# Rebalancing the x and weight low-part splits between the Vector engine and GpSimd, reordering rounding steps, and starting part of the last output projection early

A Trainium2 kernel in raw Bass, reviewed for correctness before it was run.

## The reference

~~~python
import numpy as np
import jax
import jax.numpy as jnp
def _softmax(x, axis=-1):
    return jax.nn.softmax(x, axis=axis)
def _gelu(x):
    return jax.nn.gelu(x, approximate=True)
def _silu(x):
    return jax.nn.silu(x)
def _sigmoid(x):
    return jax.nn.sigmoid(x)
def _layernorm(x, axis=-1, eps=1e-05):
    m = jnp.mean(x, axis=axis, keepdims=True)
    v = jnp.var(x, axis=axis, keepdims=True)
    return (x - m) / jnp.sqrt(v + eps)
def _scatter_add(tgt, idx, src, axis=0):
    return tgt.at[idx].add(src)
def _segment_sum(src, seg, n):
    return jax.ops.segment_sum(src, seg, n)
kernel_name = 'mk_seq_postln_d1_jaxref_r4_f3922a'
def setup_inputs(seed: int=0):
    np.random.seed(seed)
    _w = jnp.asarray
    def _L0_attn_setup():
        import jax, jax.numpy as jnp
        import numpy as np
        B, SEQ, EMBED, HEADS = (1, 1024, 1024, 16)
        HEAD_DIM = EMBED // HEADS
        ROT = 64
        MASKED_BIAS = -1000000000.0
        def _rotate_every_two(x):
            x1 = x[..., ::2]
            x2 = x[..., 1::2]
            return jnp.stack((-x2, x1), axis=-1).reshape(x.shape)
        def _apply_rope(x, sin, cos):
            sin = jnp.repeat(sin, 2, axis=-1)[None, :, None, :]
            cos = jnp.repeat(cos, 2, axis=-1)[None, :, None, :]
            return x * cos + _rotate_every_two(x) * sin
        key = jax.random.key(seed)
        ks = jax.random.split(key, 5)
        s = 0.02
        return {'hidden_states': jax.random.normal(ks[0], (B, SEQ, EMBED), jnp.float32), 'w_q': jax.random.normal(ks[1], (EMBED, EMBED), jnp.float32) * s, 'w_k': jax.random.normal(ks[2], (EMBED, EMBED), jnp.float32) * s, 'w_v': jax.random.normal(ks[3], (EMBED, EMBED), jnp.float32) * s, 'w_out': jax.random.normal(ks[4], (EMBED, EMBED), jnp.float32) * s}
    _L0_attn_in = _L0_attn_setup()
    def _L0_ffn_setup():
        import jax, jax.numpy as jnp
        import numpy as np
        key = jax.random.key(seed)
        k1, k2, k3 = jax.random.split(key, 3)
        B, S, D_in, D_out = (4, 512, 1024, 1024)
        x = jax.random.normal(k1, (B, S, D_in), dtype=jnp.float32)
        weight = jax.random.randint(k2, (D_out, D_in), -32, 32, dtype=jnp.int32).astype(jnp.int8)
        scales = (jax.random.uniform(k3, (D_out,), dtype=jnp.float32) * 0.002 + 0.0005).astype(jnp.float16)
        return {'x': x, 'weight': weight, 'scales': scales}
    _L0_ffn_in = _L0_ffn_setup()
    _d = {'L0_attn_hidden_states': _L0_attn_in['hidden_states'], 'L0_attn_w_q': _L0_attn_in['w_q'], 'L0_attn_w_k': _L0_attn_in['w_k'], 'L0_attn_w_v': _L0_attn_in['w_v'], 'L0_attn_w_out': _L0_attn_in['w_out'], 'L0_ffn_weight': _L0_ffn_in['weight'], 'L0_ffn_scales': _L0_ffn_in['scales']}
    _x0 = _d['L0_attn_hidden_states']
    _d['L0_attn_hidden_states'] = jax.random.normal(jax.random.fold_in(jax.random.key(seed), 1), (4, 512, 1024), dtype=_x0.dtype)
    del _x0
    return _d
def reference(L0_attn_hidden_states, L0_attn_w_q, L0_attn_w_k, L0_attn_w_v, L0_attn_w_out, L0_ffn_weight, L0_ffn_scales):
    def _L0_attn_ref(hidden_states, w_q, w_k, w_v, w_out):
        import jax, jax.numpy as jnp
        import numpy as np
        B, SEQ, EMBED, HEADS = (1, 1024, 1024, 16)
        HEAD_DIM = EMBED // HEADS
        ROT = 64
        MASKED_BIAS = -1000000000.0
        def _rotate_every_two(x):
            x1 = x[..., ::2]
            x2 = x[..., 1::2]
            return jnp.stack((-x2, x1), axis=-1).reshape(x.shape)
        def _apply_rope(x, sin, cos):
            sin = jnp.repeat(sin, 2, axis=-1)[None, :, None, :]
            cos = jnp.repeat(cos, 2, axis=-1)[None, :, None, :]
            return x * cos + _rotate_every_two(x) * sin
        Bt, S, E = hidden_states.shape
        q = (hidden_states @ w_q.T).reshape(Bt, S, HEADS, HEAD_DIM)
        k = (hidden_states @ w_k.T).reshape(Bt, S, HEADS, HEAD_DIM)
        v = (hidden_states @ w_v.T).reshape(Bt, S, HEADS, HEAD_DIM)
        inv_freq = 1.0 / 10000.0 ** (jnp.arange(0, ROT, 2, dtype=jnp.float32) / ROT)
        sinusoid = jnp.arange(S, dtype=jnp.float32)[:, None] * inv_freq[None, :]
        sin, cos = (jnp.sin(sinusoid), jnp.cos(sinusoid))
        q = jnp.concatenate([_apply_rope(q[..., :ROT], sin, cos), q[..., ROT:]], axis=-1)
        k = jnp.concatenate([_apply_rope(k[..., :ROT], sin, cos), k[..., ROT:]], axis=-1)
        q = q.transpose(0, 2, 1, 3).astype(jnp.float32)
        k = k.transpose(0, 2, 1, 3).astype(jnp.float32)
        v = v.transpose(0, 2, 1, 3)
        scores = jnp.einsum('bhqd,bhkd->bhqk', q, k)
        causal = jnp.tril(jnp.ones((S, S), dtype=bool))[None, None]
        scores = jnp.where(causal, scores, MASKED_BIAS)
        scores = scores / jnp.sqrt(jnp.float32(HEAD_DIM))
        attn = jax.nn.softmax(scores, axis=-1).astype(v.dtype)
        out = jnp.einsum('bhqk,bhkd->bhqd', attn, v)
        out = out.transpose(0, 2, 1, 3).reshape(Bt, S, E)
        return out @ w_out.T
    def _L0_ffn_ref(x, weight, scales):
        import jax, jax.numpy as jnp
        import numpy as np
        w_dequant = weight.astype(jnp.float32) * scales.astype(jnp.float32)[:, None]
        return jnp.einsum('bsi,oi->bso', x, w_dequant)
    x = L0_attn_hidden_states
    x = _layernorm(x + _L0_attn_ref(x, L0_attn_w_q, L0_attn_w_k, L0_attn_w_v, L0_attn_w_out), axis=-1)
    x = _layernorm(x + _L0_ffn_ref(x, L0_ffn_weight, L0_ffn_scales), axis=-1)
    return x
_drawn_inputs = setup_inputs
def setup_inputs(seed=0):
    import zlib
    import numpy as np
    out = dict(_drawn_inputs(seed))
    spreads = {}
    factors = {}
    for name, (base, spread) in spreads.items():
        noise = np.random.default_rng([zlib.crc32(name.encode()), seed]).standard_normal(out[name].shape)
        drawn = base * np.exp(spread * noise) if base else spread * noise
        out[name] = jnp.asarray(drawn.astype(out[name].dtype))
    for name, factor in factors.items():
        out[name] = (out[name] * factor).astype(out[name].dtype)
    return out
~~~

## The kernel before

This version passed the check below.

Parts that the change does not touch are left out, as marked.

~~~python
from contextlib import ExitStack
import concourse.bass as bass
from concourse import mybir
F32 = mybir.dt.float32
F32R = mybir.dt.float32r
F16 = mybir.dt.float16
I8 = mybir.dt.int8
I32 = mybir.dt.int32
ACT = mybir.ActivationFunctionType
ALU = mybir.AluOpType
P = 128
BATCHES, SEQ, EMBED = 4, 512, 1024
HEADS, HEAD_DIM = 16, 64
GROUPS = 4
GROUP_HEADS = HEADS // GROUPS
TOK_TILES = SEQ // P
E_TILES = EMBED // P
TASKS = TOK_TILES * GROUP_HEADS
UNIT = 1024
G_UNITS, WO_UNITS, W8_UNITS, X_UNITS = 6, 8, 8, 4
HALF = EMBED // 2
SCALE = float(HEAD_DIM) ** -0.5
MASKED = -1.0e30
EPS = 1e-05
QKU, VU = 4, 2
ROUNDS = 2 * (2 + 4)
PAIRS = TASKS // 2
UNITS = TASKS // 4
STEPS = TASKS + 4
def layer_program(nc, x_units, x_rows, w_units, w8_units, scales, cos_table, sin_table, out):
    ctx = ExitStack()
    with ctx:
        def sb(name, shape, dt=F32):
            return ctx.enter_context(nc.sbuf_tensor(name, shape, dt))
        def pb(name):
            return ctx.enter_context(nc.psum_tensor(name, [P, 512], F32))
        def sem(name):
            return ctx.enter_context(nc.semaphore(name))
# ... lines 39 to 82 left out
        y_loaded = [sem(f"y_loaded{t}") for t in range(TOK_TILES)]
        stored = [sem(f"stored{t}") for t in range(TOK_TILES)]
        swapped = [sem(f"swapped{i}") for i in range(2)]
        tables_loaded = sem("tables_loaded")
        w8_loaded = sem("w8_loaded")
        consts_ready = sem("consts_ready")
        consts_step = sem("consts_step")
        scale_ready = sem("scale_ready")
        w_hi_ready, w_ready = sem("w_hi_ready"), sem("w_ready")
        x_hi_ready, x_ready, x_used = sem("x_hi_ready"), sem("x_ready"), sem("x_used")
        qk_done, v_done = sem("qk_done"), sem("v_done")
        qk_evacuated = sem("qk_evacuated")
        sin_mul, cos_mul, roped = sem("sin_mul"), sem("cos_mul"), sem("roped")
        qk_hi_ready, q_ready, k_ready = sem("qk_hi_ready"), sem("q_ready"), sem("k_ready")
        v_hi_ready, v_ready = sem("v_hi_ready"), sem("v_ready")
        s_done, max_done, exp_done = sem("s_done"), sem("max_done"), sem("exp_done")
        t_done, pt_hi_ready, pt_ready = sem("t_done"), sem("pt_hi_ready"), sem("pt_ready")
        rec_done, norm_done = sem("rec_done"), sem("norm_done")
        pv_done, o_part_ready, o_sum_done = sem("pv_done"), sem("o_part_ready"), sem("o_sum_done")
# ... lines 102 to 114 left out
        def unit_tiles(w):
            return slice(2, 4) if w < UNITS // 2 else slice(0, 2)
        def v_parts(tiles, part):
            blocks = v_sb[:, tiles, :, :].rearrange("p t (a j) (c d) -> p (t a) (j c) d", j=2, c=2)
            return blocks[:, :, 0:4:3, :] if part == "hi" else blocks[:, :, 1:3, :]
        def head_rows(j):
            return slice(j * HEAD_DIM, (j + 1) * HEAD_DIM), slice(j * 2 * P, (j + 1) * 2 * P)
        def g_pos(m, tails):
            return m * G_UNITS + tails * WO_UNITS
        def wo_pos(groups, b):
            return groups * G_UNITS + b * WO_UNITS
        G_SLOT = [0, 1, 0, 1, 2, 3]
        SPLIT_STEP = {2: 4, 3: 7, 4: 8, 5: 11}
        AHEAD_STEP = {0: 13, 1: 16}
        ROUND_STEP = {12: [(0, 0), (0, 1)], 14: [(1, 0)], 15: [(1, 1)], 17: [(2, 0), (2, 1)], 18: [(3, 0), (3, 1)]}
        W8_ORDER = [0, 4, 1, 5, 2, 3, 6, 7]
        def program(body, tail, prologue, eng):
            prologue()
            with eng.Fori(0, BATCHES - 1) as b:
                with eng.Fori(0, GROUPS - 2) as g:
                    body(b, g, ahead="group")
                body(b, GROUPS - 2, ahead="group", last_x=True)
                body(b, GROUPS - 1, ahead="wo", new_x=True)
                tail(b, b * GROUPS + (GROUPS + 1))
# ... lines 139 to 145 left out
        def _(sp):
            def load_w(row, pos, unit, wait=True):
                i = unit % 2
                if wait:
                    sp.wait_ge(w_ready, pos - 1)
                sp.wait_ge(consts_ready, 1)
                sp.dma_start(w_raw[i][:, :], w_units[row, :, :]).then_inc(w_loaded[i], 16)
            def load_x(b, x):
                sp.dma_start(y[x][:, :], x_units[b * X_UNITS + x, :, :]).then_inc(x_loaded[x], 16)
            def swap_qk(m, u):
                sp.wait_ge(qk_evacuated, m * QKU + (u + 1))
                for q in range(4):
                    sp.dma_start(qk_swap[u % 2][32 * q:32 * q + 32, :],
# ... lines 159 to 176 left out
            def load_rows(b, t):
                sp.dma_start(y[t][:, :], x_rows[b * TOK_TILES + t, :, :]).then_inc(y_loaded[t], 16)
            def prologue():
                g0 = (GROUPS - 1) * G_UNITS
                sp.dma_start(w_raw[0][:, :], w_units[g0, :, :]).then_inc(w_loaded[0], 16)
                for x in range(3):
                    load_x(0, x)
                sp.dma_start(w_raw[1][:, :], w_units[g0 + 1, :, :]).then_inc(w_loaded[1], 16)
                load_x(0, 3)
                sp.dma_start(cos_sb[:, :], cos_table).then_inc(tables_loaded, 16)
                sp.dma_start(sin_sb[:, :], sin_table).then_inc(tables_loaded, 16)
                sp.dma_start(scale_raw, scales.partition_broadcast(P)).then_inc(tables_loaded, 16)
                loads(GROUPS - 1, 0, 0, "first")
                sp.wait_ge(x_ready, X_UNITS)
            def body(b, g, ahead, fill=True, new_x=False, last_x=False):
                n = b * GROUPS + g
                m, tails = n + 1, b
                if last_x:
                    for x in range(X_UNITS):
                        load_x(b + 1, x)
                if fill:
                    loads(g, m, tails, ahead)
                if ahead == "wo":
                    for t in range(TOK_TILES):
                        load_rows(b, t)
            def tail(b, groups):
                for w in range(2, WO_UNITS):
                    if w == 4:
                        sp.wait_ge(q_ready, groups * GROUP_HEADS)
                        sp.wait_ge(consts_ready, 1)
                        sp.wait_ge(k_ready, groups * GROUP_HEADS)
                        sp.wait_ge(consts_ready, 1)
                        for i in range(QKU):
                            sp.dma_start(w8_words[i], w8_units[i, :, :]).then_inc(w8_loaded, 16)
                    load_w(GROUPS * G_UNITS + w, wo_pos(groups, b) + w, w)
                if groups is not BATCHES * GROUPS:
                    for k in range(2):
                        load_w(k, wo_pos(groups, b) + WO_UNITS + k, k)
                for t in range(TOK_TILES):
                    sp.wait_ge(z_done, b * TOK_TILES + (t + 1))
                    sp.wait_ge(consts_ready, 1)
                    sp.dma_start(out[b * TOK_TILES + t, :, :], y[t][:, :]).then_inc(stored[t], 16)
            program(body, tail, prologue, sp)
            for t in range(TOK_TILES):
                sp.wait_ge(stored[t], BATCHES * 16)
        @block.gpsimd
        def _(pool):
            def split_lo(pos, loads, unit, slot):
                pool.wait_ge(w_hi_ready, pos + 1)
                nc.gpsimd.tensor_tensor(w_lo[slot][:, :], w_raw[unit % 2][:, :], f32(w_hi[slot][:, :]),
                                        ALU.subtract).then_inc(w_ready, 1)
            def rotate(m, u):
                pool.wait_ge(swapped[u % 2], (m * 2 + u // 2 + 1) * 64)
                if isinstance(m, int) and m == 0 and u == 0:
                    pool.wait_ge(tables_loaded, 48)
                nc.gpsimd.tensor_tensor(qk_swap[u % 2][:, :], qk_swap[u % 2][:, :], sin_sb[:, :],
                                        ALU.mult).then_inc(sin_mul, 1)
                nc.gpsimd.tensor_tensor(qk_raw[u][:, :], qk_raw[u][:, :], cos_sb[:, :], ALU.mult)\
                    .then_inc(cos_mul, 1)
                pool.wait_ge(sin_mul, m * QKU + (u + 1))
                pool.wait_ge(cos_mul, m * QKU + (u + 1))
                nc.gpsimd.tensor_tensor(qk_raw[u][:, :], qk_raw[u][:, :], qk_swap[u % 2][:, :], ALU.add)\
                    .then_inc(roped, 1)
            def x_low(b, x):
                pool.wait_ge(x_hi_ready, b * X_UNITS + (x + 1))
                nc.gpsimd.tensor_tensor(x_lo[:, 2 * x:2 * x + 2, :],
                                        y[x][:, :].rearrange("p (e s) -> p e s", e=2),
                                        f32(x_hi[:, 2 * x:2 * x + 2, :]), ALU.subtract).then_inc(x_ready, 1)
            def group(b, m, tails, ahead_m, ahead, last_x):
                for s in range(STEPS + 2):
                    for k, at in SPLIT_STEP.items():
                        if at == s and m is not None:
                            split_lo(g_pos(m, tails) + k, None, k, G_SLOT[k])
                    for k, at in AHEAD_STEP.items():
                        if at == s and ahead:
                            split_lo(g_pos(ahead_m, tails) + k, None, k, k)
                    if s >= 6 and s % 3 == 0 and (s - 6) // 3 < QKU and m is not None:
                        rotate(m, (s - 6) // 3)
                    if last_x and s >= 18:
                        x_low(b + 1, s - 18)
            def prologue():
                nc.gpsimd.memset(mask[:, :], 0.0).then_inc(consts_step, 1)
                nc.gpsimd.memset(ident[:, :], 0.0).then_inc(consts_step, 1)
                nc.gpsimd.memset(minus_half[:, :], -0.5).then_inc(consts_step, 1)
                pool.wait_ge(consts_step, 3)
                nc.gpsimd.affine_select(out=mask[:, SEQ - P:SEQ], in_=mask[:, SEQ - P:SEQ],
                                        compare_op=ALU.is_ge, fill=MASKED, base=0, pattern=[[-1, P]],
                                        channel_multiplier=1).then_inc(consts_step, 1)
                nc.gpsimd.affine_select(out=ident[:, :], in_=ident[:, :], compare_op=ALU.not_equal, fill=1.0,
                                        base=0, pattern=[[-1, P]], channel_multiplier=1).then_inc(consts_step, 1)
                pool.wait_ge(consts_step, 5)
                nc.gpsimd.memset(turn[:, :], 0.0).then_inc(consts_ready, 1)
                for k in range(2):
                    split_lo(k, None, k, k)
                group(0, 0, 0, 1, "group", False)
            def body(b, g, ahead, fill=True, new_x=False, last_x=False):
                n = b * GROUPS + g
                group(b, n + 1 if fill else None, b, n + 2, ahead, last_x)
            def tail(b, groups):
                for w in range(2, WO_UNITS):
                    split_lo(wo_pos(groups, b) + w, None, w, w % 4)
                def rsqrt(which, t):
                    pool.wait_ge(ve_done, b * 8 + (4 * which + t + 1))
                    nc.gpsimd.tensor_tensor(rstd[:, t:t + 1], var_eps[:, t:t + 1], minus_half[:, :],
                                            ALU.pow).then_inc(rstd_ready, 1)
# ... lines 282 to 285 left out
                if groups is not BATCHES * GROUPS:
                    for k in range(2):
                        pool.wait_ge(w8_free, b * 3 + (k + 1))
                        split_lo(wo_pos(groups, b) + WO_UNITS + k, None, k, k)
                rsqrt(1, TOK_TILES - 1)
                if groups is not BATCHES * GROUPS:
                    for t in range(TOK_TILES):
                        pool.wait_ge(stored[t], b * 16 + 16)
            program(body, tail, prologue, pool)
        @block.scalar
        def _(act):
            def copy(dst, src):
                return nc.scalar.activation(dst, src, ACT.Copy)
            def split_hi(loads, unit, slot):
                act.wait_ge(w_loaded[unit % 2], (loads + 1) * 16)
                copy(w_hi[slot][:, :], w_raw[unit % 2][:, :]).then_inc(w_hi_ready, 1)
            def g_loads(m, tails, k):
                return m * (G_UNITS // 2) + tails * (WO_UNITS // 2) + k // 2
# ... lines 304 to 355 left out
            def o_move(n, w):
                act.wait_ge(pv_done, n * PAIRS + (2 * w + 2))
                for j in range(2):
                    rows, cols = head_rows(j)
                    copy(o_part[rows, :], o_ps[w % 2][head_rows(1 - j)[0], cols]).then_inc(o_part_ready, 1)
            def ot_round(g, n, w):
                act.wait_ge(o_sum_done, n * UNITS * 2 + (2 * w + 2))
# ... lines 363 to 365 left out
            def group(n, b, g, m, tails, ahead_m, ahead, last_x):
                for s in range(STEPS + 2):
# ... lines 368 to 377 left out
                    for k, at in SPLIT_STEP.items():
                        if at == s and m is not None:
                            split_g(m, tails, k)
                    for k, at in AHEAD_STEP.items():
                        if at == s and ahead == "group":
                            split_g(ahead_m, tails, k)
                        if at == s and ahead == "wo":
                            act.wait_ge(qk_done, ahead_m * QKU + (k - 1))
                            split_hi(g_loads(ahead_m, tails, k), k, k)
                    if m is not None and s == 17:
                        v_round(m, 0)
                    if m is not None:
                        for u, j in ROUND_STEP.get(s, []):
                            qk_round(m, u, j)
                    if last_x and s >= 17 and s - 17 < X_UNITS:
                        split_x(b + 1, s - 17)
                    if m is not None and s == STEPS:
                        v_round(m, 1)
            def prologue():
                split_g(0, 0, 0)
                split_x(0, 0)
                split_x(0, 1)
                split_g(0, 0, 1)
                split_x(0, 2)
                split_x(0, 3)
                group(None, 0, 0, 0, 0, 1, "group", False)
                act.wait_ge(tables_loaded, 48)
                copy(scale_sb[:, :], scale_raw).then_inc(scale_ready, 1)
            def body(b, g, ahead, fill=True, new_x=False, last_x=False):
                n = b * GROUPS + g
                group(n, b, g, n + 1 if fill else None, b, n + 2, ahead, last_x)
            def tail(b, groups):
                for w in range(2, WO_UNITS):
                    if w < 4:
                        act.wait_ge(v_done, groups * VU)
                    elif w < 7:
                        act.wait_ge(wo_slot_free, b * 5 + (w - 3))
                    else:
                        act.wait_ge(op_done, b * 8 + 4)
                    split_hi(groups * (G_UNITS // 2) + b * (WO_UNITS // 2) + w // 2, w, w % 4)
                def int8_weights(f):
                    if f % 4 < 2:
                        act.wait_ge(wo_slot_free, b * 5 + (f % 4 + 4))
                    else:
                        act.wait_ge(op_done, b * 8 + 8)
                    act.wait_ge(w8_loaded, b * 64 + 64)
                    slot = w_hi[f] if f < 4 else w_lo[f - 4]
# ... lines 425 to 435 left out
                for t in range(1, TOK_TILES):
                    x1t_round(t)
                if groups is not BATCHES * GROUPS:
                    for k in range(2):
                        act.wait_ge(ffn_done, b * 8 + 7)
                        split_hi(groups * (G_UNITS // 2) + (b + 1) * (WO_UNITS // 2) + k // 2, k, k)
            program(body, tail, prologue, act)
        @block.vector
        def _(dve):
            def x_low(x):
                dve.wait_ge(x_hi_ready, x + 1)
                nc.vector.tensor_tensor(x_lo[:, 2 * x:2 * x + 2, :],
                                        y[x][:, :].rearrange("p (e s) -> p e s", e=2),
                                        f32(x_hi[:, 2 * x:2 * x + 2, :]), ALU.subtract).then_inc(x_ready, 1)
            def qk_low(m, u, j):
                rows, other, head = head_rows(j)[0], head_rows(1 - j)[0], u // 2 * 2 + j
                if u % 2 == 0:
                    hi, lo, seen, ready = q_st[rows, head, :], q_st[other, head, :], j + 1, q_ready
                else:
                    hi, lo, seen, ready = k_st[rows, head, :], k_lo[rows, u // 2, :], 2 + 2 * j + 2, k_ready
                dve.wait_ge(qk_hi_ready, m * ROUNDS + (ROUNDS // 2 * (u // 2) + seen))
                nc.vector.tensor_tensor(lo, qk_raw[u][rows, :], f32(hi), ALU.subtract).then_inc(ready, 1)
            def v_low(m, v):
                tiles = slice(2, 4) if v == 0 else slice(0, 2)
                dve.wait_ge(v_hi_ready, m * VU + (v + 1))
                nc.vector.tensor_tensor(v_parts(tiles, "lo"),
                                        u_ps[v][:, :].rearrange("p (a j d) -> p a j d", j=2, d=HEAD_DIM),
                                        f32(v_parts(tiles, "hi")), ALU.subtract).then_inc(v_ready, 1)
            def row_max(n, tau):
                w = task(tau)[2]
                dve.wait_ge(s_done, n * TASKS + (tau + 1))
                nc.vector.memset(turn[:, tau % 2:tau % 2 + 1], 0.0).then_inc(max_done, 1)
                dve.wait_ge(consts_ready, 1)
                nc.vector.tensor_tensor_reduce(out=prob[tau % 3][:, 0:w], in0=s_ps[tau % 2][:, 0:w],
                                               in1=mask[:, SEQ - w:SEQ], scale=-SCALE, scalar=3.0e38,
                                               op0=ALU.add, op1=ALU.min,
                                               accum_out=neg_max[:, tau % 2:tau % 2 + 1]).then_inc(max_done, 1)
            def normalise_p(n, tau):
                dve.wait_ge(exp_done, n * TASKS + (tau + 1))
                w, col = task(tau)[2], slice(tau % 2, tau % 2 + 1)
                nc.vector.reciprocal(row_rec[:, col], row_sum[:, col]).then_inc(rec_done, 1)
                dve.wait_ge(rec_done, n * TASKS + (tau + 1))
                nc.vector.tensor_scalar(prob[tau % 3][:, 0:w], prob[tau % 3][:, 0:w], row_rec[:, col], None,
                                        ALU.mult).then_inc(norm_done, 1)
            def pt_low(n, tau):
                i, p = task(tau)[0], tau // 2
                block = (slice(None), slice(0, i + 1), slice(i % 2 * P, i % 2 * P + P))
                dve.wait_ge(pt_hi_ready, n * TASKS + (tau + 1))
                nc.vector.tensor_tensor(pt_lo[p % 2][block],
                                        t_ps[tau % 2][:, 0:(i + 1) * P].rearrange("p (k q) -> p k q", q=P),
                                        f32(pt_hi[p % 2][block]), ALU.subtract).then_inc(pt_ready, 1)
            def o_add(n, w):
                if w >= 1:
                    dve.wait_ge(ot_ready, n * UNITS + w)
                dve.wait_ge(o_part_ready, n * UNITS * 2 + (2 * w + 2))
                for j in range(2):
                    rows, cols = head_rows(j)
                    nc.vector.tensor_tensor(o_sum[rows, :], o_ps[w % 2][rows, cols], o_part[rows, :], ALU.add)\
                        .then_inc(o_sum_done, 1)
            def ot_low(g, n, w):
                block = (slice(None), unit_tiles(w), bass.ds(g * 2 + w % 2, 1), slice(None))
                dve.wait_ge(ot_hi_ready, n * UNITS + (w + 1))
                dve.wait_ge(o_sum_done, n * UNITS * 2 + (2 * w + 2))
                nc.vector.tensor_tensor(ot_lo[block].rearrange("p t e q -> p t (e q)"),
                                        o_sum[:, :].rearrange("p (t q) -> p t q", q=P),
                                        f32(ot_hi[block].rearrange("p t e q -> p t (e q)")), ALU.subtract)\
                    .then_inc(ot_ready, 1)
            def group(n, b, g, m, last_x):
                for s in range(STEPS + 2):
                    if n is not None and s < TASKS:
                        row_max(n, s)
                    if n is not None and 1 <= s <= TASKS:
                        normalise_p(n, s - 1)
                    if n is not None and 2 <= s < TASKS + 2:
                        pt_low(n, s - 2)
                    if n is not None and s >= 8 and s % 4 == 0:
                        o_add(n, (s - 8) // 4)
                    if n is not None and s >= 9 and s % 4 == 1:
                        ot_low(g, n, (s - 9) // 4)
                    if m is not None and s == 17:
                        v_low(m, 0)
                    if m is not None:
                        for u, j in ROUND_STEP.get(s - 1, []):
                            qk_low(m, u, j)
                    if m is not None and s == STEPS:
                        v_low(m, 1)
            def prologue():
                for x in range(X_UNITS):
                    x_low(x)
                group(None, 0, 0, 0, False)
            def body(b, g, ahead, fill=True, new_x=False, last_x=False):
                n = b * GROUPS + g
                group(n, b, g, n + 1 if fill else None, last_x)
            def tail(b, groups):
                def half_stats(t, h, seen):
                    nc.vector.bn_stats(stats[:, t, 6 * h:6 * h + 6], y[t][:, h * HALF:(h + 1) * HALF])\
                        .then_inc(stats_done, 1)
                def row_stats(which, t, stats_seen):
                    dve.wait_ge(stats_done, b * 16 + stats_seen)
                    nc.vector.memset(turn[:, 2 + t:3 + t], 0.0).then_inc(mv_done, 1)
                    nc.vector.bn_aggr(mean_var[:, t, :], stats[:, t, :]).then_inc(mv_done, 1)
                    dve.wait_ge(mv_done, b * 16 + 2 * (4 * which + t + 1))
                    nc.vector.tensor_scalar(var_eps[:, t:t + 1], mean_var[:, t, 1:2], EPS, None, ALU.add)\
                        .then_inc(ve_done, 1)
                def normalise(which, t, ready):
                    dve.wait_ge(rstd_ready, b * 8 + (4 * which + t + 1))
                    nc.vector.tensor_scalar(y[t][:, :], y[t][:, :], mean_var[:, t, 0:1], rstd[:, t:t + 1],
                                            ALU.subtract, ALU.mult).then_inc(ready, 1)
                def x1t_low(t):
                    for k in range(2):
                        dve.wait_ge(x1t_hi_ready, b * 8 + (2 * t + k + 1))
                        nc.vector.tensor_tensor(ot_lo[:, t, 4 * k:4 * k + 4, :],
                                                u_ps[k][:, :].rearrange("p (e q) -> p e q", e=4),
                                                f32(ot_hi[:, t, 4 * k:4 * k + 4, :]), ALU.subtract)\
                            .then_inc(x1t_ready, 1)
                for q in range(2 * TOK_TILES):
                    h, t = q // TOK_TILES, q % TOK_TILES
                    if h == 0:
                        dve.wait_ge(y_loaded[t], b * 16 + 16)
                    cols = slice(h * HALF, (h + 1) * HALF)
                    dve.wait_ge(op_done, b * 8 + (q + 1))
                    nc.vector.tensor_tensor(y[t][:, cols], op_ps[h][t][:, :], y[t][:, cols], ALU.add)\
                        .then_inc(op_added, 1)
                    dve.wait_ge(op_added, b * 8 + (q + 1))
                    half_stats(t, h, None)
                    if h == 1:
# ... lines 562 to 566 left out
                normalise(0, TOK_TILES - 1, x1_done)
                dve.wait_ge(scale_ready, 1)
                for t in range(TOK_TILES):
                    for h in range(2):
                        q = 2 * t + h + 1
                        cols = slice(h * HALF, (h + 1) * HALF)
                        dve.wait_ge(ffn_done, b * 8 + q)
                        nc.vector.tensor_tensor(z_mul_sb[h][:, :], t_ps[h][:, :], scale_sb[:, cols], ALU.mult)\
                            .then_inc(z_mul, 1)
                        dve.wait_ge(z_mul, b * 8 + q)
                        nc.vector.tensor_tensor(y[t][:, cols], z_mul_sb[h][:, :], y[t][:, cols], ALU.add)\
                            .then_inc(z_added, 1)
                        dve.wait_ge(z_added, b * 8 + q)
                        half_stats(t, h, None)
                        if h == 0 and t + 1 < TOK_TILES:
# ... lines 582 to 588 left out
        def _(pe):
            def three(out_ap, a_hi, a_lo, b_hi, b_lo, first, last):
                nc.tensor.matmul(out_ap, a_hi, b_lo, start=first, stop=False)
                nc.tensor.matmul(out_ap, a_lo, b_hi, start=False, stop=False)
                return nc.tensor.matmul(out_ap, a_hi, b_hi, start=False, stop=last)
            def project_qk(m, tails, u, e, new_x_batch):
                if e == 0:
                    pe.wait_ge(w_ready, g_pos(m, tails) + (u + 1))
                    if u >= 2:
                        pe.wait_ge(qk_evacuated, m * QKU + (u - 1))
                    elif not (isinstance(m, int) and m == 0):
                        pe.wait_ge(v_ready, m * VU + (u - 1))
                if u == 0 and new_x_batch is not None and e % 2 == 0:
                    pe.wait_ge(x_ready, new_x_batch * X_UNITS + (e // 2 + 1))
                slot = G_SLOT[u]
                cols = slice(e * P, (e + 1) * P)
                mm = three(u_ps[u % 2][:, :], w_hi[slot][:, cols], w_lo[slot][:, cols],
                           x_hi[:, e, :], x_lo[:, e, :], e == 0, e == E_TILES - 1)
                if e == E_TILES - 1:
                    mm.then_inc(qk_done, 1)
            def project_v(m, tails, v, half, e):
                t = (2 if v == 0 else 0) + half
                if e % 4 == 0 and half == 0 and v == 0:
                    pe.wait_ge(w_ready, g_pos(m, tails) + (5 + e // 4))
                if e == 0 and half == 0:
                    pe.wait_ge(qk_evacuated, m * QKU + (3 + v))
                width = GROUP_HEADS * HEAD_DIM
                slot, cols = 2 + e // 4, slice((e % 4) * width, (e % 4 + 1) * width)
# ... lines 617 to 620 left out
                if half == 1 and e == E_TILES - 1:
                    mm.then_inc(v_done, 1)
                elif v == 1 and half == 1 and e % 2 == 1:
                    mm.then_inc(x_used, 1)
            def fill_pieces(m, tails, new_x_batch):
                pieces = []
                for u in range(QKU):
# ... lines 628 to 639 left out
            def scores(n, tau):
                i, j, w = task(tau)
                if tau % 4 == 0 and tau < PAIRS:
                    pe.wait_ge(q_ready, n * GROUP_HEADS + (tau // 2 + 2))
                    pe.wait_ge(k_ready, n * GROUP_HEADS + (tau // 2 + 2))
                if tau >= 2:
                    pe.wait_ge(max_done, n * TASKS * 2 + 2 * (tau - 1))
                rows, tok, bank = head_rows(j % 2)[0], slice(i * P, (i + 1) * P), s_ps[tau % 2][:, 0:w]
                nc.tensor.matmul(bank, q_st[rows, j, tok], k_lo[rows, j // 2, 0:w], start=True, stop=False)
                nc.tensor.matmul(bank, q_st[:, j, tok], k_st[:, j, 0:w], start=False, stop=True)\
                    .then_inc(s_done, 1)
            def transpose_p(n, tau):
                i = task(tau)[0]
                if tau >= 2:
                    pe.wait_ge(pt_ready, n * TASKS + (tau - 1))
                pe.wait_ge(norm_done, n * TASKS + (tau + 1))
                for k in range(i + 1):
                    mm = nc.tensor.transpose(t_ps[tau % 2][:, k * P:(k + 1) * P],
                                             prob[tau % 3][:, k * P:(k + 1) * P], ident[:, :])
                mm.then_inc(t_done, 1)
            def weigh_values(n, p):
                i, j, _ = task(2 * p)
                w = p // 2
                if p == 0:
                    pe.wait_ge(v_ready, n * VU + VU)
                if w >= 2 and p % 2 == 0:
                    pe.wait_ge(o_sum_done, n * UNITS * 2 + 2 * (w - 1))
                pe.wait_ge(pt_ready, n * TASKS + (2 * p + 2))
                o = o_ps[w % 2][:, p % 2 * 2 * P:(p % 2 + 1) * 2 * P]
                for k in range(i + 1):
# ... lines 670 to 672 left out
                    mm = nc.tensor.matmul(o[:, q], v_sb[:, k, j, :], pt_hi[p % 2][:, k, q],
                                          start=False, stop=k == i and p % 2 == 1)
                mm.then_inc(pv_done, 1)
            def group(n, b, m, tails, new_x_batch):
                pieces = fill_pieces(m, tails, new_x_batch) if m is not None else []
                for s in range(STEPS):
# ... lines 679 to 681 left out
                            scores(n, s)
                        if 2 <= s < TASKS + 2:
                            transpose_p(n, s - 2)
                        if s >= 5 and s % 2 == 1:
                            weigh_values(n, (s - 5) // 2)
                    if m is not None:
                        first, end = piece_range(s)
                        for work, args in pieces[first:end]:
                            work(*args)
                    if late:
                        scores(n, s)
            def prologue():
                pe.wait_ge(consts_ready, 1)
                group(None, 0, 0, 0, 0)
            def body(b, g, ahead, fill=True, new_x=False, last_x=False):
                n = b * GROUPS + g
                group(n, b, n + 1 if fill else None, b, b + 1 if new_x else None)
            def tail(b, groups):
                def transpose_x1(t):
                    pe.wait_ge(x1_done, b * TOK_TILES + (t + 1))
                    for e in range(E_TILES):
                        mm = nc.tensor.transpose(u_ps[e // 4][:, (e % 4) * P:(e % 4 + 1) * P],
                                                 y[t][:, e * P:(e + 1) * P], ident[:, :])
                        if e % 4 == 3:
                            mm.then_inc(x1tt_done, 1)
                def project_out(u, t):
                    h, w = u // 4, u % 4
                    if t == 0:
                        pe.wait_ge(w_ready, wo_pos(groups, b) + (u + 1))
                        if h == 0:
                            pe.wait_ge(ot_ready, b * 16 + 4 * (w + 1))
                    if u == 0 and t == 2:
                        pe.wait_ge(v_ready, groups * VU)
                    for k in range(2):
                        e, cols = 2 * w + k, slice(k * HALF, (k + 1) * HALF)
                        mm = three(op_ps[h][t][:, :], ot_hi[:, t, e, :], ot_lo[:, t, e, :],
                                   w_hi[w][:, cols], w_lo[w][:, cols], e == 0, e == E_TILES - 1)
                    if w == 3:
                        mm.then_inc(op_done, 1)
                    elif t == TOK_TILES - 1 and u < 6:
                        mm.then_inc(wo_slot_free, 1)
                for u in range(6):
                    for t in range(TOK_TILES):
                        project_out(u, t)
                for t in range(TOK_TILES):
                    if t == TOK_TILES - 1:
                        transpose_x1(0)
                    for u in (6, 7):
                        project_out(u, t)
                for t in range(TOK_TILES):
                    pe.wait_ge(x1t_ready, b * 8 + (2 * t + 2))
                    for h in range(2):
                        if t >= 1:
                            pe.wait_ge(z_mul, b * 8 + (2 * t + h - 1))
                        for e in range(E_TILES):
                            f = 4 * h + e // 2
                            if t == 0 and e % 2 == 0:
                                pe.wait_ge(w8_ready, b * 8 + (W8_ORDER.index(f) + 1))
                            slot = w_hi[f] if f < 4 else w_lo[f - 4]
                            cols = slice((e % 2) * HALF, (e % 2 + 1) * HALF)
# ... lines 742 to 745 left out
                            if t == TOK_TILES - 1 and h == 1 and e in (1, 3, 5):
                                mm.then_inc(w8_free, 1)
                        mm.then_inc(ffn_done, 1)
                        if h == 0 and t + 1 < TOK_TILES:
                            transpose_x1(t + 1)
            program(body, tail, prologue, pe)
def kernel(**inputs):
# ... lines 753 to 794 left out
    args = [nc.dram_tensor(k, v.shape, mybir.dt.from_np(v.dtype), kind="ExternalInput").ap()
            for k, v in arrays.items()]
    out = nc.dram_tensor("out", (BATCHES * TOK_TILES, P, EMBED), F32, kind="ExternalOutput").ap()
# ... lines 798 to 801 left out
~~~

## The change

The change takes work off GpSimd and fills idle TensorE time. The Vector engine takes two of the first group's weight low-part splits and half of each new batch's x low parts, so `x_ready` becomes one semaphore per x unit. ScalarE rounds the next batch's x before the value and q/k rounding of the same step, and one q rounding moves a step later. In the final group, which has no next projection to run, TensorE starts the output projection of units 0 and 1 for token tiles 2 and 3, and the tail skips those pieces.

~~~diff
--- before.py
+++ after.py
@@ -88,9 +88,10 @@
         consts_ready = sem("consts_ready")
         consts_step = sem("consts_step")
         scale_ready = sem("scale_ready")
         w_hi_ready, w_ready = sem("w_hi_ready"), sem("w_ready")
-        x_hi_ready, x_ready, x_used = sem("x_hi_ready"), sem("x_ready"), sem("x_used")
+        x_hi_ready, x_used = sem("x_hi_ready"), sem("x_used")
+        x_ready = [sem(f"x_ready{x}") for x in range(X_UNITS)]
         qk_done, v_done = sem("qk_done"), sem("v_done")
         qk_evacuated = sem("qk_evacuated")
         sin_mul, cos_mul, roped = sem("sin_mul"), sem("cos_mul"), sem("roped")
         qk_hi_ready, q_ready, k_ready = sem("qk_hi_ready"), sem("q_ready"), sem("k_ready")
@@ -125,9 +126,11 @@
             return groups * G_UNITS + b * WO_UNITS
         G_SLOT = [0, 1, 0, 1, 2, 3]
         SPLIT_STEP = {2: 4, 3: 7, 4: 8, 5: 11}
         AHEAD_STEP = {0: 13, 1: 16}
-        ROUND_STEP = {12: [(0, 0), (0, 1)], 14: [(1, 0)], 15: [(1, 1)], 17: [(2, 0), (2, 1)], 18: [(3, 0), (3, 1)]}
+        ROUND_STEP = {12: [(0, 0)], 13: [(0, 1)], 14: [(1, 0)], 15: [(1, 1)], 17: [(2, 0), (2, 1)], 18: [(3, 0), (3, 1)]}
+        EARLY_OUT = [(u, t) for u in range(2) for t in (2, 3)]
+        DVE_SPLIT = (3, 5)
         W8_ORDER = [0, 4, 1, 5, 2, 3, 6, 7]
         def program(body, tail, prologue, eng):
             prologue()
             with eng.Fori(0, BATCHES - 1) as b:
@@ -186,9 +189,10 @@
                 sp.dma_start(cos_sb[:, :], cos_table).then_inc(tables_loaded, 16)
                 sp.dma_start(sin_sb[:, :], sin_table).then_inc(tables_loaded, 16)
                 sp.dma_start(scale_raw, scales.partition_broadcast(P)).then_inc(tables_loaded, 16)
                 loads(GROUPS - 1, 0, 0, "first")
-                sp.wait_ge(x_ready, X_UNITS)
+                for x in range(X_UNITS):
+                    sp.wait_ge(x_ready[x], 1)
             def body(b, g, ahead, fill=True, new_x=False, last_x=False):
                 n = b * GROUPS + g
                 m, tails = n + 1, b
                 if last_x:
@@ -222,8 +226,10 @@
         @block.gpsimd
         def _(pool):
             def split_lo(pos, loads, unit, slot):
                 pool.wait_ge(w_hi_ready, pos + 1)
+                if isinstance(pos, int) and pos in (4, 6):
+                    pool.wait_ge(w_ready, pos)
                 nc.gpsimd.tensor_tensor(w_lo[slot][:, :], w_raw[unit % 2][:, :], f32(w_hi[slot][:, :]),
                                         ALU.subtract).then_inc(w_ready, 1)
             def rotate(m, u):
                 pool.wait_ge(swapped[u % 2], (m * 2 + u // 2 + 1) * 64)
@@ -240,20 +246,20 @@
             def x_low(b, x):
                 pool.wait_ge(x_hi_ready, b * X_UNITS + (x + 1))
                 nc.gpsimd.tensor_tensor(x_lo[:, 2 * x:2 * x + 2, :],
                                         y[x][:, :].rearrange("p (e s) -> p e s", e=2),
-                                        f32(x_hi[:, 2 * x:2 * x + 2, :]), ALU.subtract).then_inc(x_ready, 1)
+                                        f32(x_hi[:, 2 * x:2 * x + 2, :]), ALU.subtract).then_inc(x_ready[x], 1)
             def group(b, m, tails, ahead_m, ahead, last_x):
                 for s in range(STEPS + 2):
                     for k, at in SPLIT_STEP.items():
-                        if at == s and m is not None:
+                        if at == s and m is not None and not (isinstance(m, int) and m == 0 and k in DVE_SPLIT):
                             split_lo(g_pos(m, tails) + k, None, k, G_SLOT[k])
                     for k, at in AHEAD_STEP.items():
                         if at == s and ahead:
                             split_lo(g_pos(ahead_m, tails) + k, None, k, k)
                     if s >= 6 and s % 3 == 0 and (s - 6) // 3 < QKU and m is not None:
                         rotate(m, (s - 6) // 3)
-                    if last_x and s >= 18:
+                    if last_x and s in (19, 21):
                         x_low(b + 1, s - 18)
             def prologue():
                 nc.gpsimd.memset(mask[:, :], 0.0).then_inc(consts_step, 1)
                 nc.gpsimd.memset(ident[:, :], 0.0).then_inc(consts_step, 1)
@@ -383,15 +389,15 @@
                             split_g(ahead_m, tails, k)
                         if at == s and ahead == "wo":
                             act.wait_ge(qk_done, ahead_m * QKU + (k - 1))
                             split_hi(g_loads(ahead_m, tails, k), k, k)
+                    if last_x and s >= 17 and s - 17 < X_UNITS:
+                        split_x(b + 1, s - 17)
                     if m is not None and s == 17:
                         v_round(m, 0)
                     if m is not None:
                         for u, j in ROUND_STEP.get(s, []):
                             qk_round(m, u, j)
-                    if last_x and s >= 17 and s - 17 < X_UNITS:
-                        split_x(b + 1, s - 17)
                     if m is not None and s == STEPS:
                         v_round(m, 1)
             def prologue():
                 split_g(0, 0, 0)
@@ -441,13 +447,18 @@
                         split_hi(groups * (G_UNITS // 2) + (b + 1) * (WO_UNITS // 2) + k // 2, k, k)
             program(body, tail, prologue, act)
         @block.vector
         def _(dve):
-            def x_low(x):
-                dve.wait_ge(x_hi_ready, x + 1)
+            def x_low(b, x):
+                dve.wait_ge(x_hi_ready, b * X_UNITS + (x + 1))
                 nc.vector.tensor_tensor(x_lo[:, 2 * x:2 * x + 2, :],
                                         y[x][:, :].rearrange("p (e s) -> p e s", e=2),
-                                        f32(x_hi[:, 2 * x:2 * x + 2, :]), ALU.subtract).then_inc(x_ready, 1)
+                                        f32(x_hi[:, 2 * x:2 * x + 2, :]), ALU.subtract).then_inc(x_ready[x], 1)
+            def first_split_lo(k):
+                dve.wait_ge(w_hi_ready, k + 1)
+                dve.wait_ge(w_ready, k)
+                nc.vector.tensor_tensor(w_lo[G_SLOT[k]][:, :], w_raw[k % 2][:, :], f32(w_hi[G_SLOT[k]][:, :]),
+                                        ALU.subtract).then_inc(w_ready, 1)
             def qk_low(m, u, j):
                 rows, other, head = head_rows(j)[0], head_rows(1 - j)[0], u // 2 * 2 + j
                 if u % 2 == 0:
                     hi, lo, seen, ready = q_st[rows, head, :], q_st[other, head, :], j + 1, q_ready
@@ -501,8 +512,11 @@
                                         f32(ot_hi[block].rearrange("p t e q -> p t (e q)")), ALU.subtract)\
                     .then_inc(ot_ready, 1)
             def group(n, b, g, m, last_x):
                 for s in range(STEPS + 2):
+                    for k in DVE_SPLIT:
+                        if isinstance(m, int) and m == 0 and s == SPLIT_STEP[k]:
+                            first_split_lo(k)
                     if n is not None and s < TASKS:
                         row_max(n, s)
                     if n is not None and 1 <= s <= TASKS:
                         normalise_p(n, s - 1)
@@ -513,16 +527,18 @@
                     if n is not None and s >= 9 and s % 4 == 1:
                         ot_low(g, n, (s - 9) // 4)
                     if m is not None and s == 17:
                         v_low(m, 0)
+                    if last_x and s in (18, 20):
+                        x_low(b + 1, s - 18)
                     if m is not None:
                         for u, j in ROUND_STEP.get(s - 1, []):
                             qk_low(m, u, j)
                     if m is not None and s == STEPS:
                         v_low(m, 1)
             def prologue():
                 for x in range(X_UNITS):
-                    x_low(x)
+                    x_low(0, x)
                 group(None, 0, 0, 0, False)
             def body(b, g, ahead, fill=True, new_x=False, last_x=False):
                 n = b * GROUPS + g
                 group(n, b, g, n + 1 if fill else None, last_x)
@@ -598,9 +614,9 @@
                         pe.wait_ge(qk_evacuated, m * QKU + (u - 1))
                     elif not (isinstance(m, int) and m == 0):
                         pe.wait_ge(v_ready, m * VU + (u - 1))
                 if u == 0 and new_x_batch is not None and e % 2 == 0:
-                    pe.wait_ge(x_ready, new_x_batch * X_UNITS + (e // 2 + 1))
+                    pe.wait_ge(x_ready[e // 2], new_x_batch + 1)
                 slot = G_SLOT[u]
                 cols = slice(e * P, (e + 1) * P)
                 mm = three(u_ps[u % 2][:, :], w_hi[slot][:, cols], w_lo[slot][:, cols],
                            x_hi[:, e, :], x_lo[:, e, :], e == 0, e == E_TILES - 1)
@@ -687,10 +703,29 @@
                     if m is not None:
                         first, end = piece_range(s)
                         for work, args in pieces[first:end]:
                             work(*args)
+                    elif s % 4 == 3 and s // 4 < len(EARLY_OUT):
+                        u, t = EARLY_OUT[s // 4]
+                        project_out(b, n + 1, u, t, t == 2, False)
                     if late:
                         scores(n, s)
+            def project_out(b, groups, u, t, first, last):
+                h, w = u // 4, u % 4
+                if first:
+                    pe.wait_ge(w_ready, wo_pos(groups, b) + (u + 1))
+                    if h == 0:
+                        pe.wait_ge(ot_ready, b * 16 + 4 * (w + 1))
+                if u == 0 and t == 2:
+                    pe.wait_ge(v_ready, groups * VU)
+                for k in range(2):
+                    e, cols = 2 * w + k, slice(k * HALF, (k + 1) * HALF)
+                    mm = three(op_ps[h][t][:, :], ot_hi[:, t, e, :], ot_lo[:, t, e, :],
+                               w_hi[w][:, cols], w_lo[w][:, cols], e == 0, e == E_TILES - 1)
+                if w == 3:
+                    mm.then_inc(op_done, 1)
+                elif last and u < 6:
+                    mm.then_inc(wo_slot_free, 1)
             def prologue():
                 pe.wait_ge(consts_ready, 1)
                 group(None, 0, 0, 0, 0)
             def body(b, g, ahead, fill=True, new_x=False, last_x=False):
@@ -703,32 +738,17 @@
                         mm = nc.tensor.transpose(u_ps[e // 4][:, (e % 4) * P:(e % 4 + 1) * P],
                                                  y[t][:, e * P:(e + 1) * P], ident[:, :])
                         if e % 4 == 3:
                             mm.then_inc(x1tt_done, 1)
-                def project_out(u, t):
-                    h, w = u // 4, u % 4
-                    if t == 0:
-                        pe.wait_ge(w_ready, wo_pos(groups, b) + (u + 1))
-                        if h == 0:
-                            pe.wait_ge(ot_ready, b * 16 + 4 * (w + 1))
-                    if u == 0 and t == 2:
-                        pe.wait_ge(v_ready, groups * VU)
-                    for k in range(2):
-                        e, cols = 2 * w + k, slice(k * HALF, (k + 1) * HALF)
-                        mm = three(op_ps[h][t][:, :], ot_hi[:, t, e, :], ot_lo[:, t, e, :],
-                                   w_hi[w][:, cols], w_lo[w][:, cols], e == 0, e == E_TILES - 1)
-                    if w == 3:
-                        mm.then_inc(op_done, 1)
-                    elif t == TOK_TILES - 1 and u < 6:
-                        mm.then_inc(wo_slot_free, 1)
                 for u in range(6):
-                    for t in range(TOK_TILES):
-                        project_out(u, t)
+                    tiles = [t for t in range(TOK_TILES) if groups is not BATCHES * GROUPS or (u, t) not in EARLY_OUT]
+                    for t in tiles:
+                        project_out(b, groups, u, t, t == 0, t == tiles[-1])
                 for t in range(TOK_TILES):
                     if t == TOK_TILES - 1:
                         transpose_x1(0)
                     for u in (6, 7):
-                        project_out(u, t)
+                        project_out(b, groups, u, t, t == 0, False)
                 for t in range(TOK_TILES):
                     pe.wait_ge(x1t_ready, b * 8 + (2 * t + 2))
                     for h in range(2):
                         if t >= 1:
~~~

## The check

The check is the build for the chip, then a run in the instruction-level simulator with its race detector on. The run must end, and the outputs must be finite and agree with the reference within bounds. The ways it can end:

A. it passes
B. a data race: two accesses to the same memory (SBUF, PSUM or DRAM) that nothing orders, a PSUM bank conflict among them
C. a semaphore race: a wait that different increments can meet, or an increment or clear that is not ordered with a wait and can change what the wait sees
D. deadlock or hang: instructions wait on each other for ever, whether the build finds the cycle, the simulator stops, or the run times out
E. NaN or inf turns up in an output or on the way
F. wrong values: finite, but they differ from the reference by more than the check allows
G. a read of memory that was never written or still holds another tile's data, or an access out of bounds
H. the build refuses the kernel: no space, an operand or instruction that the hardware rules do not allow, or a check of the builder such as low-precision accumulation
I. the chip stops the program with an error

## The review, before the run

**`w_ready` with two incrementing engines.** In the prologue GpSimd does positions 0, 1, 2, 4, 6 and 7, and the Vector engine does 3 and 5.
- `first_split_lo(3)` waits `w_ready` >= 3, GpSimd's position 4 waits >= 4, `first_split_lo(5)` waits >= 5, and position 6 waits >= 6. The increments are totally ordered, so each threshold has one meaning.
- SP's `load_w` waits `pos - 1`. Position 5 reuses `w_raw[1]` after the Vector read at position 3 (>= 4), and position 7 after position 5 (>= 6).
- `isinstance(pos, int) and pos in (4, 6)` is true only in the prologue. Loop positions are expressions, and last-batch positions are far larger.
- There is no cycle. Before step 7 the Vector engine runs only the four `x_low` calls, which need only ScalarE's prologue splits.

**`x_ready[x]`.** The prologue increments all four from the Vector engine. Later batches use Vector for x = 0, 2 (s = 18, 20) and GpSimd for x = 1, 3 (s = 19, 21), so each gets one increment per batch.
- TensorE waits `x_ready[e // 2]` >= `new_x_batch + 1`: 1 in the prologue, then b + 2.
- For x = 1 and 3 the incrementing engine changes. Vector's increment, TensorE's wait, `x_used`, ScalarE's `split_x`, `x_hi_ready` and GpSimd's increment form a chain, so the two are ordered.

**Reuse of `y[x]`.** GpSimd's program order no longer covers the Vector reads of `y[0]` and `y[2]` before `load_rows`. Another chain does. TensorE waits all four `x_ready` in `project_qk` u = 0 and then raises `qk_done`. ScalarE evacuates, and `swap_qk` in `loads` waits `qk_evacuated` before `load_rows`. Overwriting `x_lo` is covered by `x_used` (for x = 3 by `v_done`) through `x_hi_ready`.

**ScalarE order at s = 17.** `split_x(b + 1, 0)` now precedes `v_round(m, 0)` and waits for the v = 1, half = 1 matmuls.
- Those need `qk_evacuated` for u = 2 and 3, whose evacuation comes several steps earlier. They do not need `v_round(m, 0)` or the late q/k rounds.
- TensorE's s = 19 `weigh_values` needs 16 `pt_ready`. Vector's `pt_low(15)` runs before `v_low` in its step 17. The matching ScalarE copy should sit in the unshown head of the step, ahead of the splits.
- No cycle appears. Moving round (0, 1) from 12 to 13 keeps the order of rounds, so the `qk_hi_ready` thresholds still match.

**Early output projection (least trust).** It runs when `m is None`, with b = 3, n = 15, groups = 16, at s = 3, 7, 11, 15.
- Weights: it waits `w_ready` >= `wo_pos(16, 3) + u + 1`. If units 0 and 1 were split inside this same group at s = 13 and 16, TensorE would hang at s = 3. They cannot be. `loads` runs only with `fill`, and `g_pos(n + 2, 3)` equals `wo_pos(16, 3)` only for n = 14, so the split is one group earlier.
- Inputs: `ot_ready` >= 52 and 56 covers groups 12 and 13. Group 15 writes e = 6 and 7, while the early reads use e = 0 to 3. The addresses are disjoint, though interleaved.
- PSUM: the `v_ready` >= 32 guard at t = 2 implies that `op_ps[0][2:4]` are the `u_ps` banks. With no fill, nothing else touches them until the tail. Per the Trainium skill's PSUM page, a start clears written bits over its own bank. Here only e = 0 starts, and later pieces accumulate.
- Tail: `tiles` is [0, 1] for u = 0 and 1, and `last` fires at t = 1. `wo_slot_free` still gets five increments per batch and `op_done` eight.
- `project_out` is defined before `program` calls `group`, so the closure resolves.

Numerics, shapes and dtypes are unchanged. The Vector splits are the same subtraction with all operands starting at partition 0.

Residual risk lies in the unshown `op_ps` aliasing and `loads`.

A 86%, B 5%, C 2%, D 4%, E 0.5%, F 1%, G 0.5%, H 1%, I 0%

Forecast: A

## The result

The version passed the check.

## Which parts matter

Each of these was run through the same check:

- the change without its part at lines 691 to 730 (from `if late:`) of the kernel before: passed the check

## Why

The whole version passed. The change without the early output projection also passed, so the split rebalancing, the per-unit `x_ready` and the reordered rounds do not depend on the projection. No run tests the projection with those parts removed, and none removes a single wait. What follows about single lines rests on the code.

**Two incrementers of `w_ready`.** In the first group GpSimd raises it for positions 0, 1, 2, 4, 6 and 7, and the Vector engine for 3 and 5. `dve.wait_ge(w_ready, k)` places 3 after 2 and 5 after 4. `if isinstance(pos, int) and pos in (4, 6)` places 4 after 3 and 6 after 5. Position 7 follows 6 in GpSimd's own order. A count of n therefore always means positions 0 to n-1. Without GpSimd's wait, its increment for position 4 could arrive before the Vector engine's for 3. TensorE's waits and SP's `sp.wait_ge(w_ready, pos - 1)` could then be met by the wrong split (not run).

**`x_ready`.** Each unit gets one increment per batch. The Vector engine supplies all four in the prologue. Later it takes x = 0 and 2 at s = 18 and 20, and GpSimd takes x = 1 and 3 at s = 19 and 21. TensorE's `pe.wait_ge(x_ready[e // 2], new_x_batch + 1)` asks for exactly that count. With the old single semaphore, `x_hi_ready` alone would not have ordered the two engines' increments, so a threshold could have been met by the wrong unit (not run).

**Reuse of `y[x]`.** `load_rows` overwrites what both engines read. TensorE waits for all four `x_ready` during u = 0, then raises `qk_done`. The evacuation that follows is what `sp.wait_ge(qk_evacuated, m * QKU + (u + 1))` sees before `load_rows` is issued. The link from `qk_done` to the evacuation, and the call of `swap_qk` ahead of `load_rows`, lie in lines left out.

**ScalarE at s = 17.** `split_x` now comes before `v_round(m, 0)`. The wait that `project_v` shows for the value matmuls whose completion frees the old x (v = 1) is on `qk_evacuated`, not on `v_ready` of this group. Had they needed `v_round(m, 0)`, ScalarE and TensorE would have waited for each other. Both runs that passed contain this order.

**Early projection.** It runs once, with n = 15, at s = 3, 7, 11 and 15.
- The weight wait holds without a cycle because units 0 and 1 were split during group 14.
- `ot_ready` >= 52 and >= 56 covers groups 12 and 13, while group 15 writes e = 6 and 7.
- `EARLY_OUT` begins with (0, 2), so `if u == 0 and t == 2` makes its wait on `v_ready` before either tile is written. An order beginning with (0, 3) would have written one tile ahead of that guard (not run).

**Counts in the last tail.** For u = 0 and 1 the list `tiles` is [0, 1], and `t == tiles[-1]` raises `wo_slot_free` at t = 1. Batch 3 then brings the total to 20. Had the tail passed `t == TOK_TILES - 1` there instead, the two increments would be missing and the total would stop at 18. ScalarE's later wait for 19 in `int8_weights` would never be met (not run). Had the old test stayed inside `project_out`, the early (0, 3) and (1, 3) would have raised `wo_slot_free` before the tail reads those weight slots for t = 0 and 1 (not run).

**Not settled.** That `op_ps[0][2:4]` share banks with `u_ps` is inferred from the `v_ready` guard. Nothing shown measures whether the change saves time.

## On a chip

The pass leaves timing open: the Trainium skill's "SBUF — State Buffer" page says a Vector instruction with two SBUF inputs contends with a GpSimd instruction that reads SBUF, and the moved subtractions are of that kind. The page describes a full block for the length of an instruction, so the gain may differ on a chip, though the semaphores still order the data. Nothing shown is a run on a chip.

## The review in hindsight

The forecast was right. The deciding steps were counts: the total order of `w_ready` over positions 0 to 7 with two incrementing engines, and the five `wo_slot_free` increments per batch after the tail's tile list was shortened. For the early projection, the key step was asking when units 0 and 1 are split. Had that happened at s = 13 and 16 of the same group, TensorE would have hung at s = 3. The review placed the split in group 14 from `g_pos(n + 2, 3)` and `wo_pos(16, 3)`.

At least two steps rested on inference. The bank sharing behind the `v_ready` guard was read from the guard itself. The place of the last probability copy ahead of `split_x` was said only to be where it "should sit". Both concern lines left out, and the passing runs found no fault there.

One small gap: the review noted that the guard sits at t = 2 but did not say that the first entry of `EARLY_OUT` is what makes it protect t = 3 as well.

## What to carry to other kernels

When work that raises one semaphore is divided between two engines and a threshold could be met by the wrong item's increment, either give each item its own semaphore or add waits that put the increments in one total order; this version does one for `x_ready` and the other for `w_ready`. Where an item's own semaphore is raised by different engines in turn, as `x_ready[1]` and `x_ready[3]` are, check that those increments are ordered too. When part of a loop is run early and skipped later, recount each increment that was tied to the last iteration, and check at which piece it now fires. Check also that the first early piece carries every guard the later ones rely on, and that its inputs come from an earlier step rather than a later one.
